# A change to a kernel

A Trainium2 kernel in raw Bass. Each change is traced through the code before it is run; then its result is given, and at the end why.

## The inputs

From the reference program:

~~~python
kernel_name = 'mk_flamingo_gated_d2_seqx_r8_8a50b4'
~~~

The reference program's inputs, by name, type and shape:

~~~text
x: float32 [8, 128, 128]
ctx_1024: float32 [8, 128, 128]
mask_Bx1xSxS2_ik1: int32 [8, 1, 128, 128]
mask_BxS2_if1: int32 [8, 128]
g_xattn: float32 [2]
g_ffn: float32 [2]
L0_xattn_w_out: float32 [128, 128]
L0_xattn_b_out: float32 [128]
L0_ffn_gate_w1: float32 [128, 128]
L0_ffn_gate_b1: float32 [128]
L0_ffn_gate_w2: float32 [8, 128]
L0_ffn_gate_b2: float32 [8]
L0_ffn_W1: float32 [512, 128]
L0_ffn_b1: float32 [512]
L0_ffn_W2: float32 [128, 512]
L0_ffn_b2: float32 [128]
L0_ffn_TW1: float32 [8, 512, 128]
L0_ffn_Tb1: float32 [8, 512]
L0_ffn_TW2: float32 [8, 128, 512]
L0_ffn_Tb2: float32 [8, 128]
L1_xattn_Wq_w: float32 [128, 128]
L1_xattn_Wq_b: float32 [128]
L1_xattn_Wk_w: float32 [128, 128]
L1_xattn_Wk_b: float32 [128]
L1_xattn_Wv_w: float32 [128, 128]
L1_xattn_Wv_b: float32 [128]
L1_ffn_w_router: float32 [16, 128]
L1_ffn_gate_up_proj: float32 [16, 128, 512]
L1_ffn_down_proj: float32 [16, 256, 128]
L1_ffn_w_gate: float32 [256, 128]
L1_ffn_w_up: float32 [256, 128]
L1_ffn_w_down: float32 [128, 256]
~~~

## The kernel

This version passes the check below. Parts that the changes do not touch are left out, as marked.

~~~python
from contextlib import ExitStack
import concourse.bass as bass
from concourse import mybir
ALU = mybir.AluOpType
ACT = mybir.ActivationFunctionType
F32 = mybir.dt.float32
BF16 = mybir.dt.bfloat16
I32 = mybir.dt.int32
U32 = mybir.dt.uint32
X = mybir.AxisListType.X
P = 128
MASKED_L0 = -1.0e22
MASKED_L1 = -1.0e30
EPS = 1e-5
LN_EXP_SET = "natural_log_exp_and_others"
NO_TOKEN = 1 << 20
def flamingo_gated_blocks(nc, a, out):
    B, S, D = a["x"].shape
    HEADS = 16
    HD = D // HEADS
    E0, F0, _ = a["L0_ffn_TW1"].shape
    FC = F0 // P
    RO = P // E0
    E1, _, F1X2 = a["L1_ffn_gate_up_proj"].shape
# ... lines 25 to 27 left out
    SCALE = float(D) ** -0.5
    HG = 4
    UB = HEADS // HG
    UNITS = UB * B
    TILES = B * S // P + E1 - 1
    MIN_PAIRS = B * S // P // 2
    LOADED = TILES + 1
    ROW = D + 1
    ctx = ExitStack()
    with ctx:
        def sb(name, shape, dt=F32):
            return ctx.enter_context(nc.sbuf_tensor(name, shape, dt))
        bank = [ctx.enter_context(nc.psum_tensor(f"bank{i}", [P, 512], F32)) for i in range(8)]
        sorted_acc = nc.dram_tensor("sorted_acc", (LOADED * P, D), F32, kind="Internal").ap()
        sorted_rows = nc.dram_tensor("sorted_rows", (LOADED * P, ROW), F32, kind="Internal").ap()
# ... lines 43 to 49 left out
        w_t = sb("w_t", [P, 19, P])
        WO, GW1, WK, WV, W1, W2, WQ, WG, WU, WD = 0, 1, 2, 3, 4, 8, 12, 13, 15, 17
        w_small = sb("w_small", [P, 2, P])
        gate2T = sb("gate2T", [P, E0])
        routerT = sb("routerT", [P, E1])
# ... lines 55 to 57 left out
        tgate = sb("tgate", [P, 4])
# ... lines 59 to 71 left out
        before = sb("before", [P, P], BF16)
# ... lines 73 to 87 left out
        vh = sb("vh", [P, B, D])
        xn = sb("xn", [P, B, D])
        xnT = sb("xnT", [P, B, P])
# ... lines 91 to 113 left out
        q1T = [sb(f"q1T{i}", [P, P]) for i in range(2)]
        p1 = c
        p1T = [sb(f"p1T{i}", [P, P]) for i in range(2)]
        neg_max1 = sb("neg_max1", [P, B])
        den1 = sb("den1", [P, B])
        rden1 = sb("rden1", [P, B])
        logit_max = sb("logit_max", [P, B])
        score = sb("score", [P, B])
# ... lines 122 to 143 left out
        LOADS = [(0, 2), (2, 5), (5, LOADED)]
        acc_in = keys2
        ACC_LOADS = [(0, 2), (2, 6), (6, LOADED)]
        SHARED = [(0, 0, 0, 1), (1, 0, 2, 3), (0, 1, 4, 5), (1, 1, 0, 1)]
        xs_in = [sb(f"xs_in{i}", [P, D]) for i in range(2)]
        token_of = [sb(f"token_of{i}", [P, 1], I32) for i in range(2)]
        y_out = [tail[:, 14 + i, :] for i in range(2)]
        names = """gates_loaded x_loaded0 x_loaded1 c_loaded0 c_loaded1 mask_loaded0 mask_loaded1 w_loaded small_loaded tw1_loaded tw2_loaded experts_loaded
            vector_step scalar_step pool_step
            ident_made consts_bf16 consts_made eps_made empty_made heads_made spread_made tanh_made
            bq_scaled wout_scaled x_plus_bout vh_scaled pad_copied pad_made mask_made
            var_ready rstd_ready xn_written rows_T rows_T_out_v rows_T_out_s
            pre_ready pre_out_v pre_out_s keys_made vals_made
            scores max_made probs_made probs_T probs_T_out heads_out heads_T_out heads_back o_normed o_T o_T_out
            projected x1_made xn2_made xn2_T xn2_T_out gate_hidden gate_summed
            gate_out g_made g_spread g_mixed mb1_made g_rows_made mixed mixed_out hidden gelu_made ffn_out x2_made
            var3_ready rstd3_ready xn3_made xn3_T xn3_T_out q_ready q_out scores1 max1_made probs1 probs1_T probs1_T_out
            attn1 x3_made var4_ready rstd4_ready xn4_made xn4_T xn4_T_out
            logits logit_max_made exp_made one_hot_made ranks slots_made tiles_made rows_scaled rows_filled rows_sorted
            acc_filled acc_sorted acc_loaded0 acc_loaded1 acc_loaded2
            shared_hidden shared_silu shared_act shared_out acc_made
            tiles_loaded0 tiles_loaded1 tiles_loaded2 tile_copied tile_T tile_T_out tile_hidden tile_silu tile_act act_T_ready act_T_out
            tile_y y_ready last_scattered pairs_scattered scatter_begun y_scattered0 y_scattered1""".split()
        sem = {n: ctx.enter_context(nc.semaphore(n)) for n in names}
        y_scattered = [sem["y_scattered0"], sem["y_scattered1"]]
        block = ctx.enter_context(nc.Block())
        def as_row(v):
            return v.rearrange("(a d) -> a d", a=1)
        def as_col(v):
            return v.rearrange("(d a) -> d a", a=1)
        def in_bank(i, n=4):
            return bank[i][:, 0:n * P].rearrange("p (b t) -> p b t", t=P)
        END = UNITS + 9
        GROUPS = [(-1, "cT", 0, 0, "s"), (-1, "cT", 1, 2, "s"), (-1, "xn", 0, 1, "v"),
                  (2, "w", 0, 7, "s"), (4, "xn", 1, 7, "v"),
                  (UNITS + 1, "small", 0, 0, "v"), (UNITS + 2, "w", 1, 1, "s"), (UNITS + 3, "k", 0, 0, "s"),
                  (UNITS + 4, "k", 1, 1, "v"), (UNITS + 5, "v", 0, 0, "v"), (UNITS + 6, "v", 1, 1, "v"),
                  (END, "w", 2, 0, "s"), (END, "w", 3, 1, "v"), (END + 1, "w", 4, 0, "s"), (END + 1, "w", 5, 1, "s")]
        W_GROUPS = [(0, 2), (2, 4), (4, 8), (8, 12), (12, 16), (16, 19)]
        def group(what, j):
            return [g[1:3] for g in GROUPS].index((what, j))
        def pre_emptied(what, j):
            n = group(what, j)
            e = GROUPS[n][4]
            return sem["pre_out_" + e], sum(g[4] == e for g in GROUPS[:n + 1])
        def groups_at(s, engine=None):
            return [(n, *g[1:]) for n, g in enumerate(GROUPS) if g[0] == s and engine in (None, g[4])]
        def chain_row(step, offset):
            b, r = divmod(step - offset, UB)
            return b if r == 0 and 0 <= b < B else None
        STEPS = END
        @block.sync
        def _(sp):
            def load(dst, src, s, **kw):
                sp.dma_start(dst, src, **kw).then_inc(sem[s], 16)
            for h in range(2):
                rows = slice(4 * h, 4 * h + 4)
                load(x[:, rows, :], a["x"][rows].rearrange("b s d -> s b d"), f"x_loaded{h}")
                if h == 0:
# ... lines 203 to 205 left out
            for slot, name in ((WO, "L0_xattn_w_out"), (GW1, "L0_ffn_gate_w1"), (WK, "L1_xattn_Wk_w"),
                               (WV, "L1_xattn_Wv_w"), (WQ, "L1_xattn_Wq_w")):
                load(w_raw[:, slot, :], a[name], "w_loaded")
            for slot, name, n in ((W1, "L0_ffn_W1", FC), (WG, "L1_ffn_w_gate", C1), (WU, "L1_ffn_w_up", C1)):
# ... lines 210 to 251 left out
        def _(pool):
            steps = [0]
            def step(i):
                steps[0] += 1
                i.then_inc(sem["pool_step"], 1)
                pool.wait_ge(sem["pool_step"], steps[0])
# ... lines 258 to 269 left out
            def make_vals(b):
                if b >= 2:
                    pool.wait_ge(sem["heads_out"], UB * (b - 1))
                pool.tensor_copy(vals[b % 2][:, :, 0:HD], c[:, b, :].rearrange("p (h d) -> p h d", d=HD)
                                 ).then_inc(sem["vals_made"], 1)
            def make_keys(b):
                pool.wait_ge(*pre_emptied("cT", b // 4))
                if b >= 2:
                    pool.wait_ge(sem["scores"], UB * (b - 1))
                n = HG if b == 0 else HEADS
                for h in range(0, HEADS, n):
                    pool.tensor_tensor(keys[b % 2][:, h:h + n, :], cT[:, b:b + 1, :].to_broadcast([P, n, P]),
                                       head_of[:, h:h + n].unsqueeze(2).to_broadcast([P, n, P]), ALU.mult
                                       ).then_inc(sem["keys_made"], 1)
# ... lines 284 to 291 left out
            pool.wait_ge(*pre_emptied("w", 0))
            pool.tensor_scalar(w_t[:, WO, :], w_t[:, WO, :], tgate[:, 0:1], None, ALU.mult).then_inc(sem["wout_scaled"], 1)
            pool.wait_ge(sem["small_loaded"], 11 * 16)
            step(pool.tensor_scalar(b_out[:], b_out[:], tgate[:, 0:1], None, ALU.mult))
            pool.tensor_scalar(b_q[:], b_q[:], SCALE, None, ALU.mult).then_inc(sem["bq_scaled"], 1)
            pool.wait_ge(sem["xn_written"], B)
            pool.tensor_tensor(x[:], x[:], b_out[:, :].unsqueeze(1).to_broadcast([P, B, D]), ALU.add
# ... lines 299 to 330 left out
            pool.wait_ge(*pre_emptied("v", 1))
            pool.tensor_scalar(vh[:], vh[:], tgate[:, 1:2], None, ALU.mult).then_inc(sem["vh_scaled"], 1)
            pool.wait_ge(sem["g_made"], 1)
            pool.wait_ge(sem["consts_made"], 3)
# ... lines 335 to 353 left out
            def scatter_rows(k, t, done=None):
                pool.wait_ge(sem["y_ready"], 2 * t + 2)
                pool.sem_inc(sem["scatter_begun"], 1)
                pool.indirect_dma_start(
                    out=out.rearrange("b s d -> (b s) d"), in_=y_out[k], in_offset=None, bounds_check=B * S - 1,
                    oob_is_err=False,
                    out_offset=bass.IndirectOffsetOnAxis(ap=token_of[k][:, 0:1].bitcast(U32), axis=0)
                ).then_inc(done or y_scattered[k], 16)
# ... lines 362 to 368 left out
        def _(act):
            A = nc.scalar.activation
            steps = [0]
            def step(i):
                steps[0] += 1
                i.then_inc(sem["scalar_step"], 1)
                act.wait_ge(sem["scalar_step"], steps[0])
            def inv_std(n, rows, done):
                step(A(var_ln[:, rows], mv[:, n, rows, 1], ACT.Ln, bias=eps[:, 0:1]))
                A(rstd[:, n, rows], var_ln[:, rows], ACT.Exp, scale=-0.5).then_inc(sem[done], 1)
            act.dma_start(gates[:, 0:2], as_row(a["g_xattn"]).partition_broadcast(P)).then_inc(sem["gates_loaded"], 16)
            act.dma_start(gates[:, 2:4], as_row(a["g_ffn"]).partition_broadcast(P)).then_inc(sem["gates_loaded"], 16)
            act.dma_start(c[:, 0:4, :], a["ctx_1024"][0:4].rearrange("b s d -> s b d")).then_inc(sem["c_loaded0"], 16)
            act.wait_ge(sem["gates_loaded"], 32)
            A(tgate[:], gates[:], ACT.Tanh).then_inc(sem["tanh_made"], 1)
            nc.scalar.preload_act_table_set(LN_EXP_SET)
            def empty_groups(s):
                for n, what, j, at, e in groups_at(s, "s"):
                    act.wait_ge(sem["pre_ready"], n + 1)
                    if what == "k":
                        act.wait_ge(sem["small_loaded"], 11 * 16)
                        i = A(kT[:, 4 * j:4 * j + 4, :], in_bank(at), ACT.Identity, bias=b_k[:, 0:1])
                    elif what == "cT":
                        i = A(cT[:, 4 * j:4 * j + 4, :], in_bank(at), ACT.Copy)
                    else:
                        lo, hi = W_GROUPS[j]
                        i = A(w_t[:, lo:hi, :], in_bank(at, hi - lo), ACT.Copy)
                    i.then_inc(sem["pre_out_s"], 1)
            def first_inv_std(h):
                act.wait_ge(sem["var_ready"], h + 1)
                inv_std(0, slice(4 * h, 4 * h + 4), "rstd_ready")
# ... lines 400 to 402 left out
            for s in range(STEPS):
                b = chain_row(s, 2 * UB)
                if b is not None:
                    act.wait_ge(sem["o_T"], b + 1)
                    A(oT[:], bank[7][:, 0:P], ACT.Copy).then_inc(sem["o_T_out"], 1)
                b = chain_row(s, 2 * UB + 2)
                if b is not None:
                    act.wait_ge(sem["xn2_T"], b + 1)
                    A(xnT[:, b, :], bank[7][:, 0:P], ACT.Copy).then_inc(sem["xn2_T_out"], 1)
                if s < UNITS:
                    act.wait_ge(sem["max_made"], s + 1)
                    if s >= 3:
                        act.wait_ge(sem["probs_T"], s - 2)
                    for h in range(HG):
                        i = A(probs[s % 3][:, h, :], bank[s % 3][:, h * P:(h + 1) * P], ACT.Exp,
                              bias=neg_max[:, s, h:h + 1])
                    i.then_inc(sem["probs_made"], 1)
                b = chain_row(s, 2 * UB - 2)
                if b is not None:
                    act.wait_ge(sem["heads_out"], UB * (b + 1))
                    if b >= 1:
                        act.wait_ge(sem["heads_back"], b)
                    A(o_headsT[:], in_bank(5 + b % 2), ACT.Copy).then_inc(sem["heads_T_out"], 1)
                b = chain_row(s, 2 * UB)
                if b is not None:
                    act.wait_ge(sem["var_ready"], b + 3)
                    inv_std(1, slice(b, b + 1), "rstd_ready")
                b = chain_row(s, 2 * UB + 2)
                if b is not None:
                    act.wait_ge(sem["gate_hidden"], b + 1)
                    A(relu_out[:], bank[7][:, P:2 * P], ACT.Relu, bias=b_g1[:, 0:1], accum_out=h_sum[:, b:b + 1]
                      ).then_inc(sem["gate_summed"], 1)
                    act.wait_ge(sem["gate_summed"], b + 1)
                if s == 0:
                    first_inv_std(1)
                empty_groups(s)
            act.wait_ge(sem["gate_out"], 1)
            A(gT[:], bank[2][0:E0, 0:B], ACT.Identity, scale=1.0 / S, bias=b_g2[:, 0:1]).then_inc(sem["g_made"], 1)
            empty_groups(END)
            empty_groups(END + 1)
            nc.scalar.preload_act_table_set("gelu_apprx_tanh_and_others")
            act.wait_ge(sem["mb1_made"], 1)
            for b in range(B):
                act.wait_ge(sem["hidden"], b + 1)
                for f in range(FC):
                    i = A(uT[:, b, f, :], bank[b % 2][:, f * P:(f + 1) * P], ACT.Gelu_apprx_tanh, bias=mb1[:, f, b:b + 1])
                i.then_inc(sem["gelu_made"], 1)
            nc.scalar.preload_act_table_set(LN_EXP_SET)
            act.wait_ge(sem["bq_scaled"], 1)
            for s in range(B + 5):
                if 2 <= s < B + 2:
                    b = s - 2
                    act.wait_ge(sem["q_ready"], b + 1)
                    if b >= 2:
                        act.wait_ge(sem["scores1"], b - 1)
                    A(q1T[b % 2][:], bank[2 + b % 2][:, P:2 * P], ACT.Identity, scale=SCALE, bias=b_q[:, 0:1]
                      ).then_inc(sem["q_out"], 1)
                if 5 <= s < B + 5:
                    b = s - 5
                    act.wait_ge(sem["xn4_T"], b + 1)
                    A(xnT[:, b, :], bank[7][:, 0:P], ACT.Copy).then_inc(sem["xn4_T_out"], 1)
                if 1 <= s < B + 1:
                    b = s - 1
                    act.wait_ge(sem["xn3_T"], b + 1)
                    A(xnT[:, b, :], bank[2 + b % 2][:, 0:P], ACT.Copy).then_inc(sem["xn3_T_out"], 1)
                if 3 <= s < B + 3:
                    b = s - 3
                    act.wait_ge(sem["probs1_T"], b + 1)
                    if b >= 2:
                        act.wait_ge(sem["attn1"], b - 1)
                    A(p1T[b % 2][:], bank[6][:, 0:P], ACT.Copy).then_inc(sem["probs1_T_out"], 1)
                if 2 <= s < B + 2:
                    b = s - 2
                    act.wait_ge(sem["max1_made"], b + 1)
                    A(p1[:, b, :], bank[4 + b % 2][:, 0:P], ACT.Exp, bias=neg_max1[:, b:b + 1],
                      accum_out=den1[:, b:b + 1]).then_inc(sem["probs1"], 1)
                if s < B:
                    act.wait_ge(sem["var3_ready"], s + 1)
                    inv_std(2, slice(s, s + 1), "rstd3_ready")
                if 4 <= s < B + 4:
                    b = s - 4
                    act.wait_ge(sem["var4_ready"], b + 1)
                    inv_std(3, slice(b, b + 1), "rstd4_ready")
            act.wait_ge(sem["logit_max_made"], 1)
            A(score[:], logit_max[:], ACT.Exp, scale=-1.0).then_inc(sem["exp_made"], 1)
            for i, (f, h, gate_bank, up_bank) in enumerate(SHARED):
                act.wait_ge(sem["shared_hidden"], 2 * i + 1)
                if i >= 2:
                    act.wait_ge(sem["shared_act"], i - 1)
                A(silu_sh[i % 2], bank[gate_bank][:], ACT.Silu).then_inc(sem["shared_silu"], 1)
            act.wait_ge(sem["tiles_made"], 1)
            inner = act.value_load(inner_i[0:1, 0:1], min_val=MIN_PAIRS - 1, max_val=TILES // 2 - 1)
            def tile_T_out(k, t):
                act.wait_ge(sem["tile_T"], t + 1)
                A(xs_T[k % 2], bank[k % 2][:, 0:P], ACT.Copy).then_inc(sem["tile_T_out"], 1)
            def tile_copy(k, t):
                A(xs_in[k % 2][:], sorted_in[:, bass.ds(t, 1), 0:D].rearrange("p a d -> p (a d)"), ACT.Copy
                  ).then_inc(sem["tile_copied"], 1)
            def tile_silu(k, t):
                act.wait_ge(sem["tile_hidden"], t + 1)
                A(silu_g[k % 2], bank[2 + k % 2][:, 0:F1], ACT.Silu).then_inc(sem["tile_silu"], 1)
            def pair(i):
                for k in (0, 1):
                    t = 2 * i + k
                    tile_T_out(k + 3, t + 3)
                    tile_copy(k + 4, t + 4)
                    tile_silu(k + 2, t + 2)
# ... lines 510 to 526 left out
        def _(v):
            steps = [0]
            def step(i):
                steps[0] += 1
                i.then_inc(sem["vector_step"], 1)
                v.wait_ge(sem["vector_step"], steps[0])
            def row_stats(n, b):
                step(v.bn_stats(stats[:, b, :], x[:, b, :]))
                return v.bn_aggr(mv[:, n, b, :], stats[:, b, :])
            def normed(n, b, done):
                v.tensor_scalar(xn[:, b, :], x[:, b, :], mv[:, n, b, 0:1], rstd[:, n, b:b + 1],
                                ALU.subtract, ALU.mult).then_inc(sem[done], 1)
            v.wait_ge(sem["ident_made"], 1)
            v.tensor_reduce(head_of[:], ident[:, :].rearrange("p (h d) -> p h d", d=HD), X, ALU.add
# ... lines 541 to 547 left out
            def first_stats(h):
                v.wait_ge(sem[f"x_loaded{h}"], 16)
                for b in range(4 * h, 4 * h + 4):
                    i = v.bn_stats(stats[:, b, :], x[:, b, :])
                step(i)
                for b in range(4 * h, 4 * h + 4):
                    i = v.bn_aggr(mv[:, 0, b, :], stats[:, b, :])
                i.then_inc(sem["var_ready"], 1)
            def make_mask(h):
                rows = slice(4 * h, 4 * h + 4)
                v.wait_ge(sem[f"mask_loaded{h}"], 16)
                v.tensor_scalar(mask_b[:, rows, :], mask_i[:, rows, :], 0.0, MASKED_L0, ALU.is_equal, ALU.mult
                                ).then_inc(sem["mask_made"], 1)
            def first_normed(h):
                v.wait_ge(sem["rstd_ready"], h + 1)
                for b in range(4 * h, 4 * h + 4):
                    normed(0, b, "xn_written")
# ... lines 565 to 588 left out
            for s in range(STEPS):
                if s < UNITS:
                    v.wait_ge(sem["scores"], s + 1)
                    v.tensor_reduce(neg_max[:, s, :], in_bank(s % 3), X, ALU.max, negate=True).then_inc(sem["max_made"], 1)
                if 2 <= s < UNITS + 2:
                    u = s - 2
# ... lines 595 to 599 left out
                if b is not None:
# ... lines 601 to 605 left out
                    v.tensor_tensor(o_rows[b % 2][:], heads[:, :, 0:HD],
                                    rden[:, b, :].unsqueeze(2).to_broadcast([P, HEADS, HD]), ALU.mult
                                    ).then_inc(sem["o_normed"], 1)
                b = chain_row(s, 2 * UB)
                if b is not None:
                    v.wait_ge(sem["projected"], b + 1)
                    v.wait_ge(sem["x_plus_bout"], 1)
                    v.tensor_tensor(x[:, b, :], bank[7][:, P:2 * P], x[:, b, :], ALU.add).then_inc(sem["x1_made"], 1)
                    v.wait_ge(sem["x1_made"], b + 1)
                    row_stats(1, b).then_inc(sem["var_ready"], 1)
                b = chain_row(s, 2 * UB + 1)
                if b is not None:
# ... lines 618 to 624 left out
                if s == 6:
                    v.wait_ge(sem["small_loaded"], 11 * 16)
                    v.tensor_scalar(pad_f[:], pad_i, 0.0, MASKED_L1, ALU.is_equal, ALU.mult
                                    ).then_inc(sem["pad_copied"], 1)
                empty_groups(s)
            v.wait_ge(sem["g_spread"], 1)
            step(v.tensor_copy(g_col[:], bank[2][:, 16:16 + B]))
            v.tensor_tensor(g_mix[:], g_col[:, :].unsqueeze(2).to_broadcast([P, B, RO]),
                            same_row[:, :].unsqueeze(1).to_broadcast([P, B, RO]), ALU.mult).then_inc(sem["g_mixed"], 1)
            empty_groups(END)
            v.wait_ge(sem["g_spread"], 2)
            v.tensor_tensor(mb1[:], bank[7][:, 0:FC * B].rearrange("p (c b) -> p c b", b=B),
                            b_1[:, :].unsqueeze(2).to_broadcast([P, FC, B]), ALU.add).then_inc(sem["mb1_made"], 1)
            w1_rows = w_t[:, W1:W1 + FC, :].rearrange("p c (q r) -> p (c q) r", r=RO)
            for m in range(16):
                v.wait_ge(sem["mixed"], m + 1)
                src = bank[3 + m % 4][:, :].rearrange("p (j b r) -> p j b r", b=B, r=RO)
                if m < 8:
                    to = mW1T[:, :, 4 * m:4 * m + 4, :]
                    base = w1_rows[:, 4 * m:4 * m + 4, :]
                else:
                    f, h = divmod(m - 8, 2)
                    to = mW2T[:, :, f, 4 * h:4 * h + 4, :]
                    base = w_t[:, W2 + f, :].rearrange("p (q r) -> p q r", r=RO)[:, 4 * h:4 * h + 4, :]
                v.tensor_tensor(to.rearrange("p b j r -> p j b r"), src, base.unsqueeze(2).to_broadcast([P, 4, B, RO]),
                                ALU.add).then_inc(sem["mixed_out"], 1)
            for s in range(B + 5):
                if 4 <= s < B + 4:
                    b = s - 4
                    v.wait_ge(sem["probs1"], b + 1)
                    step(v.reciprocal(rden1[:, b:b + 1], den1[:, b:b + 1]))
                    v.wait_ge(sem["attn1"], b + 1)
                    v.scalar_tensor_tensor(out=x[:, b, :], in0=bank[6][:, P:2 * P], scalar=rden1[:, b:b + 1],
                                           in1=x[:, b, :], op0=ALU.mult, op1=ALU.add).then_inc(sem["x3_made"], 1)
                if 5 <= s:
                    b = s - 5
                    v.wait_ge(sem["rstd4_ready"], b + 1)
                    normed(3, b, "xn4_made")
                if 4 <= s < B + 4:
                    b = s - 4
                    v.wait_ge(sem["x3_made"], b + 1)
                    row_stats(3, b).then_inc(sem["var4_ready"], 1)
                if 1 <= s < B + 1:
                    b = s - 1
                    v.wait_ge(sem["rstd3_ready"], b + 1)
                    normed(2, b, "xn3_made")
                if s < B:
                    v.wait_ge(sem["ffn_out"], s + 1)
                    v.scalar_tensor_tensor(out=x[:, s, :], in0=bank[s % 2][:, 0:P], scalar=tgate[:, 2:3],
                                           in1=x[:, s, :], op0=ALU.mult, op1=ALU.add).then_inc(sem["x2_made"], 1)
                if 2 <= s < B + 2:
                    b = s - 2
                    v.wait_ge(sem["scores1"], b + 1)
                    v.tensor_reduce(neg_max1[:, b:b + 1], bank[4 + b % 2][:, 0:P], X, ALU.max, negate=True
                                    ).then_inc(sem["max1_made"], 1)
                if s < B:
                    v.wait_ge(sem["x2_made"], s + 1)
                    row_stats(2, s).then_inc(sem["var3_ready"], 1)
            v.wait_ge(sem["logits"], 1)
            v.wait_ge(sem["consts_made"], 8)
            logits = bank[7][:, P:P + B * E1].rearrange("p (b e) -> p b e", e=E1)
            experts = expert_no[:, :].unsqueeze(1).to_broadcast([P, B, E1])
            v.tensor_reduce(logit_max[:], logits, X, ALU.max).then_inc(sem["logit_max_made"], 1)
            v.wait_ge(sem["logit_max_made"], 1)
            step(v.tensor_tensor(tmp_be[:], logits, logit_max[:, :].unsqueeze(2).to_broadcast([P, B, E1]), ALU.is_equal))
            step(v.scalar_tensor_tensor(out=tmp_be[:], in0=tmp_be[:], scalar=-float(E1), in1=experts, op0=ALU.mult, op1=ALU.add))
            step(v.tensor_reduce(choice[:], tmp_be[:], X, ALU.min))
            choices = choice[:, :].unsqueeze(2).to_broadcast([P, B, E1])
            numbers = expert_low[:, :].unsqueeze(1).to_broadcast([P, B, E1])
            v.tensor_tensor(one_hot_b[:], numbers, choices, ALU.is_equal).then_inc(sem["one_hot_made"], 1)
            v.tensor_tensor(one_hot[:], numbers, choices, ALU.is_equal).then_inc(sem["vector_step"], 1)
            steps[0] += 1
            v.wait_ge(sem["exp_made"], 1)
            step(v.tensor_scalar(score[:], score[:], 1.0, None, ALU.add))
            step(v.reciprocal(score[:], score[:]))
            for b in range(B // 2):
                v.tensor_scalar(x_rows[:, b, 0:D], xn[:, b, :], score[:, b:b + 1], None, ALU.mult
                                ).then_inc(sem["rows_scaled"], 1)
            v.wait_ge(sem["ranks"], 1)
            step(v.tensor_scalar(tiles_i[:], bank[6][:, 256:256 + E1], float(P - 1), None, ALU.add))
            step(v.tensor_scalar(tiles_i[:], tiles_i[:], 7, None, ALU.logical_shift_right))
            step(v.tensor_tensor(tmp_ee[:], lower[:], tiles_i[:, :].unsqueeze(1).to_broadcast([P, E1, E1]), ALU.mult))
            step(v.tensor_reduce(first[:], tmp_ee[:], X, ALU.add))
            ranks = bank[6][:, 128:128 + B * E1].rearrange("p (b e) -> p b e", e=E1)
            step(v.scalar_tensor_tensor(out=tmp_be[:], in0=first[:, :].unsqueeze(1).to_broadcast([P, B, E1]),
                                        scalar=float(P), in1=ranks, op0=ALU.mult, op1=ALU.add))
            step(v.tensor_tensor(tmp_be[:], tmp_be[:], one_hot[:], ALU.mult))
            with nc.allow_low_precision("whole numbers"):
                v.tensor_reduce(slot_i[:], tmp_be[:], X, ALU.add).then_inc(sem["slots_made"], 1)
            def shared_act(i):
                f, h, gate_bank, up_bank = SHARED[i]
                v.wait_ge(sem["shared_hidden"], 2 * i + 2)
                v.wait_ge(sem["shared_silu"], i + 1)
                v.tensor_tensor(sharedT[:, f, 4 * h:4 * h + 4, :].rearrange("p b t -> p (b t)"),
                                bank[up_bank][:], silu_sh[i % 2], ALU.mult).then_inc(sem["shared_act"], 1)
            def add_shared(h):
                v.wait_ge(sem["shared_out"], h + 1)
                xh = x[:, 4 * h:4 * h + 4, :].rearrange("p b t -> p (b t)")
                v.scalar_tensor_tensor(out=xh, in0=bank[(7, 3)[h]][:], scalar=tgate[:, 3:4], in1=xh,
                                       op0=ALU.mult, op1=ALU.add).then_inc(sem["acc_made"], 1)
            shared_act(0)
            shared_act(1)
            for b in range(B // 2, B):
                v.tensor_scalar(x_rows[:, b, 0:D], xn[:, b, :], score[:, b:b + 1], None, ALU.mult
                                ).then_inc(sem["rows_scaled"], 1)
            shared_act(2)
# ... lines 731 to 742 left out
            def tile_act(k, t):
                v.wait_ge(sem["tile_silu"], t + 1)
                v.tensor_tensor(act_r[k % 2], bank[2 + k % 2][:, F1:2 * F1], silu_g[k % 2], ALU.mult
                                ).then_inc(sem["tile_act"], 1)
            def act_T_out(k, t):
                v.wait_ge(sem["act_T_ready"], t + 1)
                v.tensor_copy(act_T[k % 2], in_bank(4 + k % 2, C1)).then_inc(sem["act_T_out"], 1)
            def y_scaled(k, t, scattered):
                if scattered is not None:
                    v.wait_ge(y_scattered[k % 2], scattered)
                v.tensor_copy(token_of[k % 2][:], sorted_in[:, bass.ds(t, 1), D:ROW].rearrange("p a d -> p (a d)").bitcast(I32)).then_inc(sem["y_ready"], 1)
                v.wait_ge(sem["tile_y"], t + 1)
                v.scalar_tensor_tensor(out=y_out[k % 2], in0=bank[6 + k % 2][:, 0:P], scalar=tgate[:, 3:4],
                                       in1=acc_in[:, bass.ds(t, 1), :].rearrange("p a d -> p (a d)"),
                                       op0=ALU.mult, op1=ALU.add).then_inc(sem["y_ready"], 1)
            tile_act(0, 0)
            def pair(i, first=False):
                for k in (0, 1):
                    t = 2 * i + k
                    act_T_out(k, t)
                    tile_act(k + 1, t + 1)
                    if first and k == 0:
                        v.wait_ge(sem["acc_loaded0"], 16)
                    y_scaled(k, t, None if first else 16 * i)
# ... lines 767 to 776 left out
        def _(pe):
            mm = pe.matmul
            def transpose(to, rows):
                n = rows.shape[0]
                return pe.transpose(to, rows, ident[0:n, 0:n])
            def col(i, n=1):
                return slice(i * P, (i + n) * P)
            def run_groups(s):
# ... lines 785 to 819 left out
            pe.wait_ge(*pre_emptied("cT", 1))
            pe.wait_ge(*pre_emptied("xn", 0))
            pe.wait_ge(sem["mask_made"], 1)
            pe.wait_ge(sem["consts_bf16"], 1)
            for s in range(STEPS):
                if s < UNITS:
                    b, g = divmod(s, UB)
                    pe.wait_ge(sem["keys_made"], g + 1 if b == 0 else UB + b)
                    if s == UNITS // 2:
                        pe.wait_ge(*pre_emptied("xn", 1))
                        pe.wait_ge(sem["mask_made"], 2)
                    if s >= 3:
# ... lines 832 to 836 left out
                if b is not None:
                    pe.wait_ge(sem["o_normed"], b + 1)
                    if b == 0:
                        pe.wait_ge(*pre_emptied("xn", 1))
                    else:
                        pe.wait_ge(sem["gate_summed"], b)
# ... lines 843 to 845 left out
                if b is not None:
                    pe.wait_ge(sem["xn2_made"], b + 1)
                    transpose(bank[7][:, 0:P], xn[:, b, :]).then_inc(sem["xn2_T"], 1)
                if 2 <= s < UNITS + 2:
                    u = s - 2
# ... lines 851 to 874 left out
                if b is not None:
                    pe.wait_ge(sem["o_T_out"], b + 1)
                    pe.wait_ge(sem["wout_scaled"], 1)
                    mm(bank[7][:, col(1)], oT[:], w_t[:, WO, :], start=True, stop=True).then_inc(sem["projected"], 1)
                b = chain_row(s, 2 * UB + 2)
                if b is not None:
                    pe.wait_ge(sem["xn2_T_out"], b + 1)
                    mm(bank[7][:, col(1)], w_t[:, GW1, :], xnT[:, b, :], start=True, stop=True).then_inc(sem["gate_hidden"], 1)
                run_groups(s)
            pe.wait_ge(sem["gate_summed"], B)
            mm(bank[2][0:E0, 0:B], gate2T[:], h_sum[:], start=True, stop=True).then_inc(sem["gate_out"], 1)
            run_groups(END)
            pe.wait_ge(sem["g_made"], 1)
            mm(bank[2][:, 16:16 + B], spread[:], gT[:], start=True, stop=True).then_inc(sem["g_spread"], 1)
            for f in range(FC):
                n = mm(bank[7][:, f * B:(f + 1) * B], tb1[:, col(f)], gT[:], start=True, stop=True)
            n.then_inc(sem["g_spread"], 1)
            run_groups(END + 1)
# ... lines 893 to 895 left out
            def mix(m):
                if m >= 4:
                    pe.wait_ge(sem["mixed_out"], m - 3)
                for j in range(4):
                    f, h = divmod(m - 8, 2)
                    w = tw1[:, 4 * m + j, :] if m < 8 else tw2[:, 4 * h + j, col(f)]
                    n = mm(bank[3 + m % 4][:, col(j)], w, g_mix[:], start=True, stop=True)
                n.then_inc(sem["mixed"], 1)
            for m in range(10):
# ... lines 905 to 907 left out
            for b in range(B):
                if b >= 2:
                    pe.wait_ge(sem["gelu_made"], b - 1)
                for f in range(FC):
                    n = mm(bank[b % 2][:, col(f)], mW1T[:, b, :, :].rearrange("p q r -> p (q r)")[:, col(f)],
                           xnT[:, b, :], start=True, stop=True)
                n.then_inc(sem["hidden"], 1)
                if b < B - 2:
                    mix(10 + b)
            pe.wait_ge(sem["mixed_out"], 16)
            pe.wait_ge(sem["pad_made"], 1)
            pe.wait_ge(sem["vh_scaled"], 1)
            pe.wait_ge(sem["g_rows_made"], 1)
            def shared_part(w, h, at):
                mm(bank[at][:], w_t[:, w, :], xnT[:, 4 * h:4 * h + 4, :], start=True, stop=True
                   ).then_inc(sem["shared_hidden"], 1)
            for s in range(B + 6):
                if 2 <= s < B + 2:
                    b = s - 2
                    pe.wait_ge(sem["xn3_T_out"], b + 1)
                    mm(bank[2 + b % 2][:, col(1)], w_t[:, WQ, :], xnT[:, b, :], start=True, stop=True
                       ).then_inc(sem["q_ready"], 1)
                if 4 <= s < B + 4:
                    b = s - 4
                    pe.wait_ge(sem["probs1_T_out"], b + 1)
                    mm(bank[6][:, col(1)], p1T[b % 2][:], vh[:, b, :], start=True, stop=True).then_inc(sem["attn1"], 1)
                if 6 <= s:
                    b = s - 6
                    pe.wait_ge(sem["xn4_T_out"], b + 1)
                    n = mm(bank[7][:, P + b * E1:P + (b + 1) * E1], xnT[:, b, :], routerT[:], start=True, stop=True)
                    if b == B - 1:
                        n.then_inc(sem["logits"], 1)
                if s < B:
                    pe.wait_ge(sem["gelu_made"], B - 1 + s if s < 2 else s + 1)
                    if s >= 2:
                        pe.wait_ge(sem["x2_made"], s - 1)
                    o = bank[s % 2][:, 0:P]
                    for f in range(FC):
                        mm(o, uT[:, s, f, :], mW2T[:, s, f, :, :].rearrange("p q r -> p (q r)"), start=(f == 0), stop=False)
                    mm(o, g_rows[:, s, :], tb2[:], start=False, stop=True).then_inc(sem["ffn_out"], 1)
                if 5 <= s < B + 5:
                    b = s - 5
                    pe.wait_ge(sem["xn4_made"], b + 1)
                    transpose(bank[7][:, 0:P], xn[:, b, :]).then_inc(sem["xn4_T"], 1)
                if 1 <= s < B + 1:
                    b = s - 1
                    pe.wait_ge(sem["xn3_made"], b + 1)
                    if b >= 2:
                        pe.wait_ge(sem["q_out"], b - 1)
                    transpose(bank[2 + b % 2][:, 0:P], xn[:, b, :]).then_inc(sem["xn3_T"], 1)
                if 3 <= s < B + 3:
                    b = s - 3
                    pe.wait_ge(sem["probs1"], b + 1)
                    if b >= 1:
                        pe.wait_ge(sem["x3_made"], b)
                    transpose(bank[6][:, 0:P], p1[:, b, :]).then_inc(sem["probs1_T"], 1)
                if 2 <= s < B + 2:
                    b = s - 2
                    pe.wait_ge(sem["q_out"], b + 1)
                    if b >= 2:
                        pe.wait_ge(sem["probs1"], b - 1)
                    o = bank[4 + b % 2][:, 0:P]
                    mm(o, q1T[b % 2][:], kT[:, b, :], start=True, stop=False)
                    mm(o, ident_b[:], pad_b[:, b, :], start=False, stop=True).then_inc(sem["scores1"], 1)
                if s == B + 2:
                    pe.wait_ge(sem["x2_made"], B)
                    shared_part(WG, 0, 0)
                if s == B + 4:
                    shared_part(WU, 0, 1)
            def shared(i):
                f, h, gate_bank, up_bank = SHARED[i]
                for w, at in ((WG, gate_bank), (WU, up_bank)):
                    shared_part(w + f, h, at)
            pe.wait_ge(sem["q_out"], B)
            shared_part(WG + 1, 0, 2)
            pe.wait_ge(sem["one_hot_made"], 1)
            pe.wait_ge(sem["consts_bf16"], 3)
            mm(bank[6][:, P:P + B * E1], before[:], one_hot_b[:], start=True, stop=False, skip_group_check=True)
            for b in range(B - 1):
                mm(bank[6][:, P + (b + 1) * E1:P + B * E1], ones_b[:],
                   one_hot_b[:, b:b + 1, :].to_broadcast([P, B - 1 - b, E1]), start=False, stop=(b == B - 2),
                   skip_group_check=True)
            for b in range(B):
                n = mm(bank[6][:, 256:256 + E1], ones_b[:], one_hot_b[:, b, :], start=False, stop=(b == B - 1),
                       skip_group_check=True)
            n.then_inc(sem["ranks"], 1)
            def shared_down(h):
                for b in range(4 * h, 4 * h + 4):
                    for f in range(C1):
                        n = mm(bank[(7, 3)[h]][:, col(b % 4)], sharedT[:, f, b, :], w_t[:, WD + f, :],
                               start=(f == 0), stop=(f == C1 - 1))
                n.then_inc(sem["shared_out"], 1)
# ... lines 1000 to 1010 left out
            def experts_of(t, n):
                _, e = nc.values_load_multi_w_load_instructions(
                    tile_expert[0:1, bass.ds(t, n)], engines=(mybir.EngineType.PE,), min_val=0, max_val=E1 - 1,
                    skip_runtime_bounds_check_because="a count, and clamped to the last expert where it is computed")
                return e
            def tile_transpose(k, t):
                pe.wait_ge(sem["tile_copied"], t + 1)
                transpose(bank[k % 2][:, 0:P], xs_in[k % 2][:]).then_inc(sem["tile_T"], 1)
            def tile_hidden(k, t, e):
                pe.wait_ge(sem["tile_T_out"], t + 1)
                mm(bank[2 + k % 2][:], xs_T[k % 2], gate_up[:, bass.ds(e, 1), :].rearrange("p a f -> p (a f)"),
                   start=True, stop=True).then_inc(sem["tile_hidden"], 1)
            def act_transpose(k, t):
                pe.wait_ge(sem["tile_act"], t + 1)
                for f in range(C1):
                    n = transpose(bank[4 + k % 2][:, col(f)], act_r[k % 2][:, col(f)])
                n.then_inc(sem["act_T_ready"], 1)
            def tile_down(k, t, e, first=False):
                pe.wait_ge(sem["act_T_out"], t + 1)
                if not first:
                    pe.wait_ge(sem["y_ready"], 2 * t)
                for f in range(C1):
                    n = mm(bank[6 + k % 2][:, 0:P], act_T[k % 2][:, f, :],
                           down[:, bass.ds(e, 1), f, :].rearrange("p a h -> p (a h)"), start=(f == 0), stop=(f == C1 - 1))
                n.then_inc(sem["tile_y"], 1)
# ... lines 1036 to 1044 left out
            def pair(i, first=False, last=False):
                e = experts_of(2 * i, 3 if last else 5)
                for k in (0, 1):
                    t = 2 * i + k
                    tile_down(k, t, e[k], first and k == 0)
                    if not last:
                        tile_transpose(k + 4, t + 4)
                    act_transpose(k + 1, t + 1)
                    if not last:
                        tile_hidden(k + 3, t + 3, e[k + 3])
                if last:
                    tile_down(0, t + 1, e[2])
# ... lines 1057 to 1060 left out
_INS = ['x', 'ctx_1024', 'mask_Bx1xSxS2_ik1', 'mask_BxS2_if1', 'g_xattn', 'g_ffn', 'L0_xattn_w_out', 'L0_xattn_b_out',
# ... lines 1062 to 1065 left out
def kernel(**inputs):
# ... lines 1067 to 1072 left out
    for name in _INS:
        arr = _np.ascontiguousarray(inputs[name])
        arrays[f"in_{name}"] = arr
        args[name] = nc.dram_tensor(f"in_{name}", arr.shape, _mybir.dt.from_np(arr.dtype), kind="ExternalInput").ap()
    out = nc.dram_tensor("out_x", inputs["x"].shape, _mybir.dt.float32, kind="ExternalOutput").ap()
# ... lines 1078 to 1081 left out
~~~

## The check

Each version is built for the chip and then run in the instruction-level simulator with its race detector on. The run must end, and the outputs must be finite and agree with the reference within bounds. A version can fail by a data race, a semaphore race, a deadlock, NaN or inf, wrong values, a read of memory that it has not written, or a refusal by the build. The simulator fills memory that was never written with NaN and refuses most reads of bytes that still belong to an earlier tile.

## Change 1, to the kernel above

~~~diff
--- before.py
+++ after.py
@@ -157,7 +157,7 @@
             scores max_made probs_made probs_T probs_T_out heads_out heads_T_out heads_back o_normed o_T o_T_out
             projected x1_made xn2_made xn2_T xn2_T_out gate_hidden gate_summed
             gate_out g_made g_spread g_mixed mb1_made g_rows_made mixed mixed_out hidden gelu_made ffn_out x2_made
-            var3_ready rstd3_ready xn3_made xn3_T xn3_T_out q_ready q_out scores1 max1_made probs1 probs1_T probs1_T_out
+            var3_ready rstd3_ready xn3_made xn3_T xn3_T_out q_ready q_out scores1 max1_made probs1 rden1_made probs1_T probs1_T_out
             attn1 x3_made var4_ready rstd4_ready xn4_made xn4_T xn4_T_out
             logits logit_max_made exp_made one_hot_made ranks slots_made tiles_made rows_scaled rows_filled rows_sorted
             acc_filled acc_sorted acc_loaded0 acc_loaded1 acc_loaded2
@@ -449,7 +449,12 @@
                 i.then_inc(sem["gelu_made"], 1)
             nc.scalar.preload_act_table_set(LN_EXP_SET)
             act.wait_ge(sem["bq_scaled"], 1)
-            for s in range(B + 5):
+            for s in range(B + 6):
+                if 3 <= s < B + 3:
+                    b = s - 3
+                    act.wait_ge(sem["max1_made"], b + 1)
+                    A(p1[:, b, :], bank[4 + b % 2][:, 0:P], ACT.Exp, bias=neg_max1[:, b:b + 1],
+                      accum_out=den1[:, b:b + 1]).then_inc(sem["probs1"], 1)
                 if 2 <= s < B + 2:
                     b = s - 2
                     act.wait_ge(sem["q_ready"], b + 1)
@@ -459,30 +464,25 @@
                       ).then_inc(sem["q_out"], 1)
                 if 5 <= s < B + 5:
                     b = s - 5
-                    act.wait_ge(sem["xn4_T"], b + 1)
-                    A(xnT[:, b, :], bank[7][:, 0:P], ACT.Copy).then_inc(sem["xn4_T_out"], 1)
-                if 1 <= s < B + 1:
-                    b = s - 1
-                    act.wait_ge(sem["xn3_T"], b + 1)
-                    A(xnT[:, b, :], bank[2 + b % 2][:, 0:P], ACT.Copy).then_inc(sem["xn3_T_out"], 1)
+                    act.wait_ge(sem["var4_ready"], b + 1)
+                    inv_std(3, slice(b, b + 1), "rstd4_ready")
                 if 3 <= s < B + 3:
                     b = s - 3
                     act.wait_ge(sem["probs1_T"], b + 1)
                     if b >= 2:
                         act.wait_ge(sem["attn1"], b - 1)
                     A(p1T[b % 2][:], bank[6][:, 0:P], ACT.Copy).then_inc(sem["probs1_T_out"], 1)
-                if 2 <= s < B + 2:
-                    b = s - 2
-                    act.wait_ge(sem["max1_made"], b + 1)
-                    A(p1[:, b, :], bank[4 + b % 2][:, 0:P], ACT.Exp, bias=neg_max1[:, b:b + 1],
-                      accum_out=den1[:, b:b + 1]).then_inc(sem["probs1"], 1)
+                if 1 <= s < B + 1:
+                    b = s - 1
+                    act.wait_ge(sem["xn3_T"], b + 1)
+                    A(xnT[:, b, :], bank[2 + b % 2][:, 0:P], ACT.Copy).then_inc(sem["xn3_T_out"], 1)
                 if s < B:
                     act.wait_ge(sem["var3_ready"], s + 1)
                     inv_std(2, slice(s, s + 1), "rstd3_ready")
-                if 4 <= s < B + 4:
-                    b = s - 4
-                    act.wait_ge(sem["var4_ready"], b + 1)
-                    inv_std(3, slice(b, b + 1), "rstd4_ready")
+                if 6 <= s:
+                    b = s - 6
+                    act.wait_ge(sem["xn4_T"], b + 1)
+                    A(xnT[:, b, :], bank[7][:, 0:P], ACT.Copy).then_inc(sem["xn4_T_out"], 1)
             act.wait_ge(sem["logit_max_made"], 1)
             A(score[:], logit_max[:], ACT.Exp, scale=-1.0).then_inc(sem["exp_made"], 1)
             for i, (f, h, gate_bank, up_bank) in enumerate(SHARED):
@@ -648,38 +648,41 @@
                     base = w_t[:, W2 + f, :].rearrange("p (q r) -> p q r", r=RO)[:, 4 * h:4 * h + 4, :]
                 v.tensor_tensor(to.rearrange("p b j r -> p j b r"), src, base.unsqueeze(2).to_broadcast([P, 4, B, RO]),
                                 ALU.add).then_inc(sem["mixed_out"], 1)
-            for s in range(B + 5):
-                if 4 <= s < B + 4:
-                    b = s - 4
-                    v.wait_ge(sem["probs1"], b + 1)
-                    step(v.reciprocal(rden1[:, b:b + 1], den1[:, b:b + 1]))
-                    v.wait_ge(sem["attn1"], b + 1)
-                    v.scalar_tensor_tensor(out=x[:, b, :], in0=bank[6][:, P:2 * P], scalar=rden1[:, b:b + 1],
-                                           in1=x[:, b, :], op0=ALU.mult, op1=ALU.add).then_inc(sem["x3_made"], 1)
-                if 5 <= s:
-                    b = s - 5
+            for s in range(B + 6):
+                if s < B:
+                    v.wait_ge(sem["ffn_out"], s + 1)
+                    v.scalar_tensor_tensor(out=x[:, s, :], in0=bank[s % 2][:, 0:P], scalar=tgate[:, 2:3],
+                                           in1=x[:, s, :], op0=ALU.mult, op1=ALU.add).then_inc(sem["x2_made"], 1)
+                if 3 <= s < B + 3:
+                    b = s - 3
+                    v.wait_ge(sem["scores1"], b + 1)
+                    v.tensor_reduce(neg_max1[:, b:b + 1], bank[4 + b % 2][:, 0:P], X, ALU.max, negate=True
+                                    ).then_inc(sem["max1_made"], 1)
+                if 6 <= s:
+                    b = s - 6
                     v.wait_ge(sem["rstd4_ready"], b + 1)
                     normed(3, b, "xn4_made")
                 if 4 <= s < B + 4:
                     b = s - 4
-                    v.wait_ge(sem["x3_made"], b + 1)
-                    row_stats(3, b).then_inc(sem["var4_ready"], 1)
+                    v.wait_ge(sem["rden1_made"], b + 1)
+                    v.wait_ge(sem["attn1"], b + 1)
+                    v.scalar_tensor_tensor(out=x[:, b, :], in0=bank[6][:, P:2 * P], scalar=rden1[:, b:b + 1],
+                                           in1=x[:, b, :], op0=ALU.mult, op1=ALU.add).then_inc(sem["x3_made"], 1)
                 if 1 <= s < B + 1:
                     b = s - 1
                     v.wait_ge(sem["rstd3_ready"], b + 1)
                     normed(2, b, "xn3_made")
                 if s < B:
-                    v.wait_ge(sem["ffn_out"], s + 1)
-                    v.scalar_tensor_tensor(out=x[:, s, :], in0=bank[s % 2][:, 0:P], scalar=tgate[:, 2:3],
-                                           in1=x[:, s, :], op0=ALU.mult, op1=ALU.add).then_inc(sem["x2_made"], 1)
-                if 2 <= s < B + 2:
-                    b = s - 2
-                    v.wait_ge(sem["scores1"], b + 1)
-                    v.tensor_reduce(neg_max1[:, b:b + 1], bank[4 + b % 2][:, 0:P], X, ALU.max, negate=True
-                                    ).then_inc(sem["max1_made"], 1)
-                if s < B:
                     v.wait_ge(sem["x2_made"], s + 1)
                     row_stats(2, s).then_inc(sem["var3_ready"], 1)
+                if 3 <= s < B + 3:
+                    b = s - 3
+                    v.wait_ge(sem["probs1"], b + 1)
+                    v.reciprocal(rden1[:, b:b + 1], den1[:, b:b + 1]).then_inc(sem["rden1_made"], 1)
+                if 4 <= s < B + 4:
+                    b = s - 4
+                    v.wait_ge(sem["x3_made"], b + 1)
+                    row_stats(3, b).then_inc(sem["var4_ready"], 1)
             v.wait_ge(sem["logits"], 1)
             v.wait_ge(sem["consts_made"], 8)
             logits = bank[7][:, P:P + B * E1].rearrange("p (b e) -> p b e", e=E1)
@@ -921,22 +924,7 @@
             def shared_part(w, h, at):
                 mm(bank[at][:], w_t[:, w, :], xnT[:, 4 * h:4 * h + 4, :], start=True, stop=True
                    ).then_inc(sem["shared_hidden"], 1)
-            for s in range(B + 6):
-                if 2 <= s < B + 2:
-                    b = s - 2
-                    pe.wait_ge(sem["xn3_T_out"], b + 1)
-                    mm(bank[2 + b % 2][:, col(1)], w_t[:, WQ, :], xnT[:, b, :], start=True, stop=True
-                       ).then_inc(sem["q_ready"], 1)
-                if 4 <= s < B + 4:
-                    b = s - 4
-                    pe.wait_ge(sem["probs1_T_out"], b + 1)
-                    mm(bank[6][:, col(1)], p1T[b % 2][:], vh[:, b, :], start=True, stop=True).then_inc(sem["attn1"], 1)
-                if 6 <= s:
-                    b = s - 6
-                    pe.wait_ge(sem["xn4_T_out"], b + 1)
-                    n = mm(bank[7][:, P + b * E1:P + (b + 1) * E1], xnT[:, b, :], routerT[:], start=True, stop=True)
-                    if b == B - 1:
-                        n.then_inc(sem["logits"], 1)
+            for s in range(B + 8):
                 if s < B:
                     pe.wait_ge(sem["gelu_made"], B - 1 + s if s < 2 else s + 1)
                     if s >= 2:
@@ -945,34 +933,49 @@
                     for f in range(FC):
                         mm(o, uT[:, s, f, :], mW2T[:, s, f, :, :].rearrange("p q r -> p (q r)"), start=(f == 0), stop=False)
                     mm(o, g_rows[:, s, :], tb2[:], start=False, stop=True).then_inc(sem["ffn_out"], 1)
-                if 5 <= s < B + 5:
-                    b = s - 5
-                    pe.wait_ge(sem["xn4_made"], b + 1)
-                    transpose(bank[7][:, 0:P], xn[:, b, :]).then_inc(sem["xn4_T"], 1)
-                if 1 <= s < B + 1:
-                    b = s - 1
+                if 8 <= s:
+                    b = s - 8
+                    pe.wait_ge(sem["xn4_T_out"], b + 1)
+                    n = mm(bank[7][:, P + b * E1:P + (b + 1) * E1], xnT[:, b, :], routerT[:], start=True, stop=True)
+                    if b == B - 1:
+                        n.then_inc(sem["logits"], 1)
+                if 4 <= s < B + 4:
+                    b = s - 4
+                    pe.wait_ge(sem["probs1"], b + 1)
+                    if b >= 1:
+                        pe.wait_ge(sem["x3_made"], b)
+                    transpose(bank[6][:, 0:P], p1[:, b, :]).then_inc(sem["probs1_T"], 1)
+                if 2 <= s < B + 2:
+                    b = s - 2
                     pe.wait_ge(sem["xn3_made"], b + 1)
                     if b >= 2:
                         pe.wait_ge(sem["q_out"], b - 1)
                     transpose(bank[2 + b % 2][:, 0:P], xn[:, b, :]).then_inc(sem["xn3_T"], 1)
                 if 3 <= s < B + 3:
                     b = s - 3
-                    pe.wait_ge(sem["probs1"], b + 1)
-                    if b >= 1:
-                        pe.wait_ge(sem["x3_made"], b)
-                    transpose(bank[6][:, 0:P], p1[:, b, :]).then_inc(sem["probs1_T"], 1)
-                if 2 <= s < B + 2:
-                    b = s - 2
                     pe.wait_ge(sem["q_out"], b + 1)
                     if b >= 2:
                         pe.wait_ge(sem["probs1"], b - 1)
                     o = bank[4 + b % 2][:, 0:P]
                     mm(o, q1T[b % 2][:], kT[:, b, :], start=True, stop=False)
                     mm(o, ident_b[:], pad_b[:, b, :], start=False, stop=True).then_inc(sem["scores1"], 1)
-                if s == B + 2:
+                if 7 <= s < B + 7:
+                    b = s - 7
+                    pe.wait_ge(sem["xn4_made"], b + 1)
+                    transpose(bank[7][:, 0:P], xn[:, b, :]).then_inc(sem["xn4_T"], 1)
+                if 4 <= s < B + 4:
+                    b = s - 4
+                    pe.wait_ge(sem["probs1_T_out"], b + 1)
+                    mm(bank[6][:, col(1)], p1T[b % 2][:], vh[:, b, :], start=True, stop=True).then_inc(sem["attn1"], 1)
+                if 2 <= s < B + 2:
+                    b = s - 2
+                    pe.wait_ge(sem["xn3_T_out"], b + 1)
+                    mm(bank[2 + b % 2][:, col(1)], w_t[:, WQ, :], xnT[:, b, :], start=True, stop=True
+                       ).then_inc(sem["q_ready"], 1)
+                if s == B + 4:
                     pe.wait_ge(sem["x2_made"], B)
                     shared_part(WG, 0, 0)
-                if s == B + 4:
+                if s == B + 6:
                     shared_part(WU, 0, 1)
             def shared(i):
                 f, h, gate_bank, up_bank = SHARED[i]
~~~

### Trace

1. The diff, hunk by hunk.
- Names: `rden1_made` is added.
- ACT loop, now `range(B + 6)`: the order is probs1 (b=s-3), q_out (s-2), inv_std 3 (s-5), p1T copy (s-3), xn3_T copy (s-1), inv_std 2 (s), xn4_T copy (s-6). Banks 2 to 7; q1T, p1T, p1, den1, xnT, var_ln.
- DVE loop, now `range(B + 6)`: x2 (s), max1 (s-3), normed 3 (s-6), x3 (s-4), normed 2 (s-1), stats 2 (s), reciprocal (s-3) with `rden1_made`, stats 3 (s-4).
- PE loop, now `range(B + 8)`: ffn (s), router (s-8), probs1_T (s-4), xn3_T (s-2), scores (s-3), xn4_T (s-7), attn (s-4), q (s-2). `shared_part` moves to s == B+4 and s == B+6.

2. Ranges. `x_loaded{h}` and `slice(4 * h, 4 * h + 4)` over h in 0, 1 give B = 8. PE runs s = 0..15, and router b = s-8 ends at 7, so `logits` is incremented. xn4_T covers s = 7..14, b = 0..7. ACT runs 0..13, so s-6 ends at 7 and s-5 is bounded by `5 <= s < B + 5`. DVE s-6 ends at 7. Every block still makes eight trips.

3. New name. By count the list now has 128 semaphores, and the Trainium skill gives 256 per core, of which some are reserved, so one more likely fits on what is printed. `rden1_made` has one incrementer, the DVE reciprocal, and one waiter, `v.wait_ge(sem["rden1_made"], b + 1)`. Each value comes from one instruction. The removed `step(...)` took its own `steps[0]` count with it, so later `vector_step` values remain consistent.

4. Does any engine wait on itself or round a cycle? First trips:
- s=0: PE ffn0; DVE x2_0, stats2_0 (var3=1); ACT inv_std2(0) gives rstd3=1.
- s=1: DVE x2_1, normed2(0) gives xn3_made=1. ACT s=1 waits `xn3_T` 1, which comes from PE s=2.
- PE s=2: ffn2 needs x2_made 1; xn3_T(0) needs xn3_made 1; q0 needs xn3_T_out 1, from ACT s=1. All are met.
- ACT s=2: q_out(0), then xn3_T_out(1), which needs PE s=3's transpose. PE s=3: xn3_T(1) needs xn3_made 2 (DVE s=2, on rstd3 2 from ACT s=1); scores(0) needs q_out 1 (ACT s=2, before its wait on xn3_T); q1 needs xn3_T_out 2.
- DVE s=3: max1(0) needs scores1 1 from PE s=3; normed2(2) needs rstd3 3 from ACT s=2; stats2_3; reciprocal(0) needs probs1 1, the first item of ACT s=3, on max1_made 1. Met.
- ACT s=3: p1T copy(0) needs probs1_T 1 from PE s=4, which needs probs1 1. Met.
- DVE s=4: x3(0) needs rden1_made 1 from s=3 and attn1 1 from PE s=4, which needs probs1_T_out 1 from ACT s=3. Met.

5. Middle trip, s=7. PE: ffn7 needs x2_made 6; probs1_T(3) needs probs1 4 (ACT s=6) and x3_made 3 (DVE s=6); xn3_T(5) needs xn3_made 6 (DVE s=6); scores(4) needs q_out 5 (ACT s=6, before that trip's transposed copies); xn4_T(0) needs xn4_made 1 (DVE s=6, on rstd4 1 from ACT s=5, on var4 1 from the end of DVE s=4); attn(3) needs probs1_T_out 4 (ACT s=6, after probs1_T(3)); q5 needs xn3_T_out 6 (ACT s=6).
ACT s=6 ends on xn4_T 1, which PE gives before attn(3). In general ACT s waits on PE at most s+1, PE s+1 on DVE at most s and on earlier items of ACT s, and DVE s on PE s, on ACT s-1 and, for the reciprocal, on the first item of ACT s. That item needs max1(s-3), which DVE s does before the reciprocal. No cycle appears.

6. Last trips. ACT s=13 waits xn4_T 8, from PE s=14, on xn4_made 8 from DVE s=13, on rstd4 8 from ACT s=12, on var4 8 from DVE s=11. DVE x3(7) at s=11 needs attn1 8 from PE s=11, which needs probs1_T_out 8 from ACT s=10. PE s=15 router(7) needs xn4_T_out 8. The chain drains.

7. Bank 7: may xn4_T(b) overwrite columns that ACT still reads, or may the router write collide with the read? The Trainium skill's PSUM page makes a collision a matter of bank and quadrant, not address. At PE s = b+7 the router(b-1) comes earlier in the same trip and waited `xn4_T_out` b, so read b-1 is done. After xn4_T(b) the next PE write to bank 7 is router(b), on `xn4_T_out` b+1. It never overlaps a read. The removed early router position is replaced by this one; the order of the pair matters, and it holds.

8. Bank 6: probs1_T(b) waits `x3_made` b, so DVE's read of attn(b-1) is done, and attn(b-1) itself waited for ACT's copy. attn(b) waits `probs1_T_out` b+1. ACT reads of columns 0:P and DVE reads of P:2P are thereby never concurrent. With b=0 there is no x3 wait, but `mixed_out` 16 before the loop covers DVE's earlier reads.

9. Banks 4 and 5: scores(b) waits probs1 b-1, so exp(b-2) is complete, and exp waits `max1_made`, so DVE's reduction is done too. For b=2 the wait is probs1 1. Accumulation: the pair with `start=True`, then `start=False`, is adjacent, with no other matmul between.

10. Banks 2 and 3: xn3_T(b) waits q_out b-1, so the q_out(b-2) read is done and the T copy b-2 preceded q(b-2). q(b) waits `xn3_T_out` b+1. Banks 0 and 1: ffn(s) waits x2_made s-1.
`shared_part(WG, 0, 0)` at s=12 waits x2_made 8 and reads xnT 0..3; router(4) in that trip waited xn4_T_out 5. The bank 1 call at s=14 follows the same wait.

11. SBUF reuse. q1T[b%2]: the kept `scores1` b-1 wait covers scores(b-2). p1T[b%2]: `attn1` b-1. xnT[b]: the xn4 copy follows q(b), whose q_ready ACT itself waited for. xn[b]: normed3(b) is downstream of xn3_T(b) through the chain to rstd4.
x[b]: x3(b) follows normed2(b); attn1 b+1 is downstream of xn3_made b+1, so that read is complete. stats[b] and var_ln[b]: the second use depends on var3 and rstd3 of the same b through the same chain.

12. Same-engine read-after-write on DVE: the Trainium skill warns that the drain does not make this safe without a semaphore. rden1[b] read by x3(b): closed by `rden1_made`. x3 to bn_stats: `v.wait_ge(sem["x3_made"], b + 1)`. x2 to bn_stats: `x2_made` s+1. mv read by normed: through var and rstd. den1 read by the reciprocal: probs1, incremented by the exp that carries `accum_out`. p1 read by the transpose: the same semaphore. Each one is fenced.

13. After the loops: the bank 6 ranks matmul waits one_hot_made, downstream of all x3 reads. The bank 2 shared matmul waits `q_out` B. Logits are read after `logits`. Operands keep their engines and shapes. Waiters in omitted lines cannot be judged, but no existing semaphore's total changed.

14. Weighing. No printed place yields a fault. The riskiest new access is the bank 7 interleave of xn4_T, ACT's copy and the router across the two engines' shifted trips, closed by `pe.wait_ge(sem["xn4_T_out"], b + 1)` placed before the next transpose. The next riskiest is rden1 without `step`, closed by `rden1_made`. The forecast is that the version passes.

Verdict before the run: it passes the check (chance of passing: 92 in 100).

### Result

The version passed the check.

## Why change 1 passed

A near version failed with a data race:

~~~text
RaceCondition: Single-core race (core 0)
WRITE(xnT) without proper synchronization with prior op READ(xnT) which is PE instruction #627, but this WRITE is only synchronized with PE instructions through #625.
Prior Instruction I-2747 :  PE Matmult wait:S[x2_made]>=8 out=[dt.float32@bank0_set:[[512, 128], [1, 512]]] in=[dt.float32@xnT_set:[[1024, 128], [1, 512]], dt.float32@w_t_set+1664:[[2432, 128], [1, 128]]] start_tensor_calc=True stop_tensor_calc=True tile_size=(128, 128) tile_position=(0, 0)  update:S[shared_hidden]++1
[cut]
~~~

From that version to this one:

~~~diff
--- before.py
+++ after.py
@@ -973,8 +973,8 @@
                     mm(bank[2 + b % 2][:, col(1)], w_t[:, WQ, :], xnT[:, b, :], start=True, stop=True
                        ).then_inc(sem["q_ready"], 1)
-                if s == B + 2:
+                if s == B + 4:
                     pe.wait_ge(sem["x2_made"], B)
                     shared_part(WG, 0, 0)
-                if s == B + 4:
+                if s == B + 6:
                     shared_part(WU, 0, 1)
             def shared(i):
~~~

The place most easily broken is the early shared matmul. `shared_part(WG, 0, 0)` reads `xnT[:, 0:4, :]`, and ACT writes row b of `xnT` in the copy that increments `xn4_T_out`. PE's only wait on that copy is the router's `pe.wait_ge(sem["xn4_T_out"], b + 1)`, now at b = s - 8.

With `if s == B + 4:` and B = 8, trip 12 issues router(4) first. Its wait for 5 means that rows 0 to 3 are written before the matmul reads them.

The near version kept `if s == B + 2:`. In trip 10 the last router is b = 2, waiting for 3, so row 3 is uncovered. The race message names a bank0 matmul that waits `S[x2_made]>=8`: this call. ACT's write of row 3 follows only xn4_T(3), likely #625, since attn(6) and the shared matmul (#627) come after it in that trip. `x2_made` does not order ACT's xn4 copy of row 3.

The message states the rule: a write must be ordered with the prior read. Before the change the router ran at b = s - 6, so trip 10 had waited for 5. On a chip, row 3 could be read stale; not run.

The trace in hindsight. The forecast was right. Step 10 decided it: "router(4) in that trip waited xn4_T_out 5". Step 14 ranked the bank 7 interleave and `rden1` as riskiest; the near version's run shows the shared matmul's trip to be a real hazard.

False steps: step 3, "the list now has 128 semaphores": the printed names come to 129. Step 13, "no existing semaphore's total changed": removing `step(v.reciprocal(...))` takes 8 from `vector_step`; its waits count in `steps[0]`, so they stay matched.

The run settles, for the simulator only, the doubt in step 13 about waiters in left-out lines.

To carry over. When a pipeline stage moves to a later trip, recheck each consumer that has no wait of its own on that stage's result and leans on a neighbour's wait: compute the count the neighbour has waited for in that trip against the rows read.
